# A change to a kernel

A Trainium2 kernel in raw Bass. Each change is traced through the code before it is run; then its result is given, and at the end why.

## The inputs

From the reference program:

~~~python
kernel_name = 'mk_audio_tower_d1_tok_audfeat256_r4_7dd29d'
~~~

The reference program's inputs, by name, type and shape:

~~~text
x: float32 [16, 256, 64]
L0_tok_w: float32 [5, 1, 64]
L0_tok_b: float32 [64]
L0_tok_gamma: float32 [64]
L0_tok_beta: float32 [64]
L0_tok_alpha: float32 [64]
L0_attn_wqv_w: float32 [1536, 64]
L0_attn_wqv_b: float32 [1536]
L0_attn_wk: float32 [8, 64]
L0_attn_fanin_w: float32 [64, 64]
L0_attn_fanin_b: float32 [64]
L0_ffn_router_w1: float32 [64, 32]
L0_ffn_router_b1: float32 [32]
L0_ffn_router_w2: float32 [32, 6]
L0_ffn_router_b2: float32 [6]
L0_ffn_expert_w1: float32 [6, 64, 64]
L0_ffn_expert_b1: float32 [6, 64]
L0_ffn_expert_w2: float32 [6, 64, 64]
L0_ffn_expert_b2: float32 [6, 64]
L0_ffn_expert_w3: float32 [6, 64, 64]
L0_ffn_expert_b3: float32 [6, 64]
~~~

## The kernel

This version passes the check below. Parts that the changes do not touch are left out, as marked.

~~~python
from contextlib import ExitStack
# ... lines 2 to 7 stand in the diff
NB, T_IN, C = 16, 256, 64
TAPS = 5
T = T_IN // 2
NH = 8
P = 128
BG = 2
NG = NB // BG
GC = BG * T
TQ = 4
# ... lines 17 to 50 stand in the diff
        tmp = sb("tmp", [P, NB, C])
        tmp2 = sb("tmp2", [P, NB, C])
        small = sb("small", [P, 8, NB])
        ones = sb("ones", [P, P])
        XT = sb("XT", [P, NB, T])
        x_now = sb("x_now", [P, BG, T])
        x_next = sb("x_next", [P, BG, T])
        neg_x = sb("neg_x", [P, NB, NJ, TQ])
        neg_xw = sb("neg_xw", [P, NB, NH])
# ... lines 60 to 62 left out
        wk8 = sb("wk8", [P, NH])
# ... lines 64 to 66 left out
        qn = sb("qn", [P, NH, BG, T])
# ... lines 68 to 72 left out
        den1 = sb("den1", [P, NH, BG])
        rden = sb("rden", [P, NH, BG])
        OT = sb("OT", [P, NG, T])
# ... lines 76 to 83 stand in the diff
        ident = cst("ident")
        wq = cst("wq").rearrange("p (m n) -> p m n", m=4)
# ... lines 86 to 107 stand in the diff
        neg_x_ready = sem("neg_x_ready")
        xw_psum, xw_ready = sem("xw_psum"), sem("xw_ready")
        base_ready = sem("base_ready")
        x_copied = sem("x_copied")
        qp_ready = sem("qp_ready")
        q_ready = sem("q_ready")
        vp_ready, v_ready = sem("vp_ready"), sem("v_ready")
        win_ready = sem("win_ready")
        dve_half, act_half = sem("dve_half"), sem("act_half")
        half_free = sem("half_free")
        e_ready = sem("e_ready")
        norm_step = sem("norm_step")
# ... lines 120 to 128 stand in the diff
        h2c_ready = sem("h2c_ready")
        y_psum, result_ready, stored = sem("y_psum"), sem("result_ready"), sem("stored")
# ... lines 131 to 152 stand in the diff
            def step(ins):
                steps[0] += 1
                ins.then_inc(pool_step, 1)
                pool.wait_ge(pool_step, steps[0])
            step(nc.gpsimd.memset(ones[:], 1.0))
            step(nc.gpsimd.memset(hot[:], 0.0))
            pool.wait_ge(wk_ready, 1)
            step(nc.gpsimd.tensor_copy(hot[0:C, :, 30], abs_wk[0:C, :]))
# ... lines 161 to 167 stand in the diff
            def group(G, last):
                pool.wait_ge(vp_ready, G * BG + BG)
                flat = XT[:].rearrange("p b t -> p (b t)")
# ... lines 171 to 175 left out
                with pool.Fori(0, NJ // 2) as J:
                    for half in range(2):
                        pool.wait_ge(half_free, G * NHALF + J * 2 + (half + 1))
                        nc.gpsimd.tensor_copy(window[:, half, :, :],
                                              hot[:, :, bass.ds(J * -4 + (30 - 2 * half), 32)]).then_inc(win_ready, 1)
            pool.wait_ge(xt_ready, 4)
# ... lines 182 to 187 stand in the diff
                :, bass.ds(G * (BG * NJ * TQ) + J * (2 * TQ) + (b * NJ * TQ + half * TQ + g), 1)]
            if engine is nc.scalar:
                return nc.scalar.activation(dst, qn[:, :, b, :], ACT.Relu, bias=minus_x)
            return nc.vector.tensor_scalar(dst, qn[:, :, b, :], minus_x, 0.0, ALU.add, ALU.max)
# ... lines 192 to 198 stand in the diff
            act.wait_ge(act_in, 2)
            nc.scalar.activation(small[:, 2, :], small[:, 1, :], ACT.Sqrt).then_inc(act_out, 1)
            act.wait_ge(act_in, 3)
            nc.scalar.activation(tmp2[:], tmp[:], ACT.Relu).then_inc(act_out, 1)
            act.wait_ge(act_in, 4)
            nc.scalar.activation(tmp2[:], tmp[:], ACT.Square).then_inc(act_out, 1)
# ... lines 205 to 210 left out
            def group(G, last):
# ... lines 212 to 219 left out
                for k in range(BANKS):
                    for hd in range(HEADS_PER_BANK * k, HEADS_PER_BANK * (k + 1)):
                        for b in range(BG):
                            e = nc.scalar.activation(
                                A[:, hd, b, :], R[:, hd, b * T:(b + 1) * T], ACT.Exp, scale=-0.25,
                                bias=neg_xw[:].rearrange("p b h -> p (b h)")[:, bass.ds(G * (BG * NH) + (b * NH + hd), 1)],
                                accum_out=den[:, hd, b:b + 1])
                    e.then_inc(e_ready, 1)
                for k in range(BANKS):
                    act.wait_ge(tp_ready, G * BANKS + (k + 1))
                    nc.scalar.activation(AT[:, 2 * k:2 * k + 2, :, :],
                                         ps[:, 4 + k % 2, :].rearrange("p (h b t) -> p h b t", h=2, b=BG),
                                         ACT.Copy).then_inc(at_ready, 1)
            act.wait_ge(xw_ready, 1)
            nc.scalar.activation(small[:, 7, :], small[:, 5, :], ACT.Exp, scale=0.0)
            act.wait_ge(neg_x_ready, 8)
            with act.Fori(0, NG - 1) as G:
# ... lines 237 to 275 stand in the diff
            def step(ins):
                steps[0] += 1
                ins.then_inc(dve_step, 1)
                dve.wait_ge(dve_step, steps[0])
            def over_c(ap):
                return ap.unsqueeze(2).to_broadcast([P, NB, C])
            def over_b(ap):
                return ap.unsqueeze(1).to_broadcast([P, NB, C])
            dve.wait_ge(const_loaded, 16)
            step(nc.vector.tensor_scalar(inv_wk[:], cst("wk"), -1.0, None, ALU.mult))
            step(nc.vector.tensor_tensor(abs_wk[:], cst("wk"), inv_wk[:], ALU.max))
            step(nc.vector.tensor_scalar(abs_wk[:], abs_wk[:], TINY, None, ALU.max))
            step(nc.vector.tensor_scalar(sgn_wk[:], cst("wk"), 0.0, 2.0, ALU.is_ge, ALU.mult))
            step(nc.vector.tensor_scalar(sgn_wk[:], sgn_wk[:], -1.0, None, ALU.add))
# ... lines 290 to 311 stand in the diff
                dve.wait_ge(act_out, turn)
                step(nc.vector.reciprocal(small[:, 3, :], small[:, 2, :]))
                step(nc.vector.tensor_tensor(small[:, 3, :], small[:, 3, :], small[:, 1, :], ALU.mult))
# ... lines 315 to 327 stand in the diff
                step(nc.vector.tensor_reduce(small[:, 0, :], source, AX.X, ALU.add))
                step(nc.vector.tensor_scalar(small[:, 4, :], small[:, 0, :], 1.0 / C, None, ALU.mult))
                nc.vector.tensor_tensor(tmp[:], source, over_c(small[:, 4, :]), ALU.subtract).then_inc(act_in, 1)
                dve.wait_ge(act_out, turn)
# ... lines 332 to 350 stand in the diff
                    for bank in range(2):
                        for k in range(2):
                            hd = 4 * bank + 2 * turn + k
                            ins = nc.vector.tensor_scalar(
                                qn[:, hd, :, :],
# ... lines 356 to 370 stand in the diff
                for b in range(BG):
                    dve.wait_ge(vp_ready, G * BG + (BG + b + 1))
                    nc.vector.tensor_tensor(V[:, b, :, :], ps[:, 4 + 2 * b:6 + 2 * b, :],
                                            rw("bv").rearrange("p (d n) -> p d n", d=2), ALU.add).then_inc(v_ready, 1)
                for k in range(BANKS):
# ... lines 376 to 381 left out
                    nc.vector.tensor_tensor(A[:, hs, :, :], A[:, hs, :, :],
                                            rden[:, hs, :].unsqueeze(3).to_broadcast([P, HEADS_PER_BANK, BG, T]),
                                            ALU.mult).then_inc(a_ready, 1)
            def save_o(G):
                dve.wait_ge(o_done, G + 1)
# ... lines 387 to 413 stand in the diff
            step(nc.vector.tensor_tensor(rt[:, 4], ps[:, 6, 0:NB * NE].rearrange("p (b e) -> p b e", e=NE),
# ... lines 415 to 425 stand in the diff
            step(nc.vector.tensor_tensor(rank6[:, 0], other, mine, ALU.is_equal))
            step(nc.vector.tensor_tensor(rank6[:, 0], rank6[:, 0], lower, ALU.mult))
            step(nc.vector.tensor_tensor(rank6[:, 1], other, mine, ALU.is_gt))
# ... lines 429 to 477 stand in the diff
                        for half in range(2):
                            rows = slice(C * half, C * half + C)
                            ins = nc.tensor.matmul(ps[:, 4 + 2 * turn + half, k * GC:(k + 1) * GC],
# ... lines 481 to 489 left out
            def group(G, last):
# ... lines 491 to 527 left out
                for k in range(BANKS):
                    pe.wait_ge(at_ready, G * BANKS + (k + 1))
                    for hd in range(HEADS_PER_BANK * k, HEADS_PER_BANK * (k + 1)):
                        for d in range(2):
                            for b in range(BG):
                                attn = (AT, A)[d]
                                ins = nc.tensor.matmul(ps[C * b:C * b + C, 6, 0:T],
                                                       V[:, b, d, hd * C:(hd + 1) * C], attn[:, hd, b, :],
                                                       start=(hd == 0 and d == 0), stop=(hd == NH - 1 and d == 1),
                                                       skip_group_check=True)
# ... lines 538 to 665 stand in the diff
    arrays = _pack(inputs)
    nc = _bacc.Bacc("TRN2", target_bir_lowering=False, num_devices=1)
# ... lines 668 to 672 left out
~~~

## The check

Each version is built for the chip and then run in the instruction-level simulator with its race detector on. The run must end, and the outputs must be finite and agree with the reference within bounds. A version can fail by a data race, a semaphore race, a deadlock, NaN or inf, wrong values, a read of memory that it has not written, or a refusal by the build. The simulator fills memory that was never written with NaN and refuses most reads of bytes that still belong to an earlier tile.

## Change 1, to the kernel above

~~~diff
--- before.py
+++ after.py
@@ -2,6 +2,7 @@
 import concourse.bass as bass
 from concourse import mybir
 F32 = mybir.dt.float32
+BF16 = mybir.dt.bfloat16
 ALU = mybir.AluOpType
 ACT = mybir.ActivationFunctionType
 AX = mybir.AxisListType
@@ -17,34 +18,45 @@
 NJ = 32 // 2
 HEADS_PER_BANK = 512 // GC
 NE, RH = 6, 32
-NP = NE // 2
 TINY = 1e-30
 CONV_EPS, LN_EPS = 1e-3, 1e-5
-CHUNK_B = 4
+X_ROWS = T_IN + 4
+LOAD_G = 2
+GH = NG // 2
+PARTS = 3
+CK = PARTS * BG * NE
 COLS = {}
-_at = 0
-for _name, _n in [("ident", P), ("wq", 4 * 2 * C), ("wv", NH * C), ("wk", NH), ("bq", NH), ("fan", P),
-                  ("w1", NE * C), ("w2", NP * P), ("w3", NP * C), ("rw1", RH), ("rw2", NE), ("b1", NP),
-                  ("b2", NP), ("rb1", 1), ("b3", C), ("pick", NP * P)]:
-    COLS[_name] = (_at, _at + _n)
-    _at += _n
-NCOLS = _at
+for _names in ([("ident", P), ("conv_w", TAPS), ("wk", NH), ("bq", NH), ("wq", 4 * 2 * C), ("wv", NH * C)],
+               [("fan", P), ("rw1", BG * RH), ("rw2", BG * NE), ("rb1", 1), ("b1", NE), ("b2", NE), ("b3", P),
+                ("w1", NE * P), ("w2", NE * P), ("w3", NE * P), ("pick", NE * P)]):
+    _at = 0
+    for _name, _n in _names:
+        COLS[_name] = (len(_names) > 6, _at, _at + _n)
+        _at += _n
+    if len(_names) > 6:
+        NCOLS2 = _at
+    else:
+        NCOLS = _at
 ROWS = {}
 _at = 0
-for _name, _n in [("conv_w", TAPS * C), ("conv_b", C), ("gamma", C), ("beta", C), ("alpha", C), ("fan_b", C),
+for _name, _n in [("conv_b", 2 * C), ("gamma", C), ("beta", C), ("alpha", C), ("fan_b", C),
                   ("bv", 2 * NH * C), ("rb2", NE), ("lower", NE * NE)]:
     ROWS[_name] = (_at, _at + _n)
     _at += _n
 NROWS = _at
-def build(nc, x_pad, cols, rows, out):
+def build(nc, x_t, cols, cols2, rows, out):
     with ExitStack() as ctx:
         def sb(name, shape):
             return ctx.enter_context(nc.sbuf_tensor(name, shape, F32))
         def sem(name):
             return ctx.enter_context(nc.semaphore(name))
-        const = sb("const", [P, NCOLS])
+        const = [sb("const", [P, NCOLS]), sb("const2", [P, NCOLS2])]
         row = sb("row", [P, NROWS])
-        x5 = sb("x5", [P, NB, TAPS, C])
+        xc = sb("xc", [P, NG, X_ROWS])
+        conv = sb("conv", [P, TAPS, P])
+        pick_b = ctx.enter_context(nc.sbuf_tensor("pick_b", [P, NE * P], BF16))
+        part_b = ctx.enter_context(nc.sbuf_tensor("part_b", [P, NB * NE], BF16))
+        cwT_b = ctx.enter_context(nc.sbuf_tensor("cwT_b", [P, NG, T], BF16))
         h = sb("h", [P, NB, C])
         base = sb("base", [P, NB, C])
         xn2x = sb("xn2x", [P, NB, 2, C])
@@ -76,8 +88,8 @@
         ps = ctx.enter_context(nc.psum_tensor("ps", [P, 8, 512], F32))
         R = ps[:, 0:4, :].rearrange("p k (h n) -> p (k h) n", n=GC)
         def cst(name):
-            a, b = COLS[name]
-            return const[:, a:b]
+            k, a, b = COLS[name]
+            return const[k][:, a:b]
         def rw(name):
             a, b = ROWS[name]
             return row[:, a:b]
@@ -86,22 +98,24 @@
         wv = cst("wv")
         Dt = D[:, 0, :, :].rearrange("p g n -> p (g n)")
         Du = D[:, 1, :, :].rearrange("p g n -> p (g n)")
-        gate = Dt[:, 0:1024]
+        gate = Dt[:, 0:1024].rearrange("p (g t) -> p g t", g=NG)
         yT = Dt[:, 1024:2048].rearrange("p (g t) -> p g t", g=NG)
         X2T = Dt[:, 2048:3072].rearrange("p (g t) -> p g t", g=NG)
-        rhT = Dt[:, 3072:5120].rearrange("p (i g t) -> p i g t", i=2, g=NG)
-        cwT = Dt[:, 5120:7168].rearrange("p (i g t) -> p i g t", i=2, g=NG)
+        rhT = Dt[:, 3072:4096].rearrange("p (g t) -> p g t", g=NG)
+        cwT = Dt[:, 4096:5120].rearrange("p (g t) -> p g t", g=NG)
+        cw = Dt[:, 5120:5120 + NG * CK].rearrange("p (g k n) -> p g k n", g=NG, k=PARTS)
         H1 = Du[:, 0:1024].rearrange("p (k n) -> p k n", k=2)
         H2 = Du[:, 1024:2048].rearrange("p (k n) -> p k n", k=2)
         H2c = Du[:, 2048:3072].rearrange("p (k n) -> p k n", k=2)
         result = Du[:, 3072:4096].rearrange("p (b c) -> p b c", b=NB)
         rt = Du[:, 4096:4096 + 8 * 96].rearrange("p (k b e) -> p k b e", k=8, e=NE)
         rank6 = Du[:, 5120:5120 + 2 * 576].rearrange("p (k b e f) -> p k b e f", k=2, b=NB, e=NE)
-        const_loaded, rows_loaded = sem("const_loaded"), sem("rows_loaded")
-        x_loaded = [sem(f"x_loaded{i}") for i in range(NB // CHUNK_B)]
+        const_loaded, const2_loaded, rows_loaded = sem("const_loaded"), sem("const2_loaded"), sem("rows_loaded")
+        x_loaded = [sem(f"x_loaded{i}") for i in range(NG // LOAD_G)]
         dve_step = sem("dve_step")
         pool_step = sem("pool_step")
         wk_ready = sem("wk_ready")
+        conv_ready, conv_done = sem("conv_ready"), sem("conv_done")
         stat_ready, stat_summed = sem("stat_ready"), sem("stat_summed")
         act_in, act_out = sem("act_in"), sem("act_out")
         xn_ready, xt_psum, xt_ready = sem("xn_ready"), sem("xt_psum"), sem("xt_ready")
@@ -120,9 +134,11 @@
         a_ready = sem("a_ready")
         tp_ready, at_ready = sem("tp_ready"), sem("at_ready")
         o_done, o_saved = sem("o_done"), sem("o_saved")
+        gate_ready, centred, squared = sem("gate_ready"), sem("centred"), sem("squared")
         y_ready, fan_done = sem("y_ready"), sem("fan_done")
         x2_ready, x2t_psum, x2t_ready = sem("x2_ready"), sem("x2t_psum"), sem("x2t_ready")
         rh_psum, rh_ready, logit_psum = sem("rh_psum"), sem("rh_ready"), sem("logit_psum")
+        pick_ready = sem("pick_ready")
         cw_ready, cwt_psum, cwt_ready = sem("cw_ready"), sem("cwt_psum"), sem("cwt_ready")
         h1_psum, h1_ready = sem("h1_psum"), sem("h1_ready")
         h2_psum, h2_ready = sem("h2_psum"), sem("h2_ready")
@@ -131,22 +147,21 @@
         NHALF = 2 * NJ // 2
         BANKS = 4
         ACT_PIECES = ((0, 1), (2, 1), (3, 1))
-        CHUNKS = [(i, g) for g in range(0, NG, CHUNK_B) for i in range(2)]
-        UNITS = [(n, p) for n in range(len(CHUNKS)) for p in range(NP)]
+        UNITS = [(n, e) for n in range(2) for e in range(NE)]
+        def bs(n):
+            return slice(n * NB // 2, (n + 1) * NB // 2)
         block = ctx.enter_context(nc.Block())
         @block.sync
         def _(sp):
-            for k in range(NB // CHUNK_B):
-                b = slice(k * CHUNK_B, (k + 1) * CHUNK_B)
-                for first, n in ((0, 2), (2, 2), (4, 1)):
-                    src = x_pad[b, first:first + T_IN, :].rearrange("b (t r) c -> t b r c", r=2)[:, :, 0:n, :]
-                    sp.dma_start(x5[:, b, first:first + n, :], src).then_inc(x_loaded[k], 16)
-            for n, (i, g) in enumerate(CHUNKS):
+            for k in range(NG // LOAD_G):
+                g = slice(k * LOAD_G, (k + 1) * LOAD_G)
+                sp.dma_start(xc[:, g, :], x_t[:, g, :]).then_inc(x_loaded[k], 16)
+            sp.dma_start(const[1][:], cols2).then_inc(const2_loaded, 16)
+            for n in range(2):
                 sp.wait_ge(result_ready, n + 1)
-                view = out.rearrange("(g i) t c -> i t g c", i=2)[i, :, g:g + CHUNK_B, :]
-                mine = result.rearrange("p (g i) c -> p i g c", i=2)[:, i, g:g + CHUNK_B, :]
-                sp.dma_start(view, mine).then_inc(stored, 16)
-            sp.wait_ge(stored, 16 * len(CHUNKS))
+                b = slice(n * NB // 2, (n + 1) * NB // 2)
+                sp.dma_start(out[b].rearrange("b t c -> t b c"), result[:, b, :]).then_inc(stored, 16)
+            sp.wait_ge(stored, 32)
         @block.gpsimd
         def _(pool):
             steps = [0]
@@ -161,7 +176,7 @@
             step(nc.gpsimd.tensor_copy(hot[C:P, :, 31], abs_wk[C:P, :]))
             step(nc.gpsimd.tensor_scalar(start_w[:], abs_wk[:].unsqueeze(2).to_broadcast([P, NH, P]), -0.25, None,
                                          ALU.mult))
-            pool.wait_ge(xn_ready, 1)
+            pool.wait_ge(xn_ready, 4)
             step(nc.gpsimd.tensor_tensor(base[:], h[:], xn2x[:, :, 0, :], ALU.add))
             nc.gpsimd.tensor_tensor(base[:], base[:], rw("fan_b").unsqueeze(1).to_broadcast([P, NB, C]),
                                     ALU.add).then_inc(base_ready, 1)
@@ -182,6 +197,8 @@
             with pool.Fori(0, NG - 1) as G:
                 group(G, False)
             group(NG - 1, True)
+            pool.wait_ge(const2_loaded, 16)
+            nc.gpsimd.tensor_copy(pick_b[:], cst("pick")).then_inc(pick_ready, 1)
         def relu_piece(engine, G, J, half, g, b):
             dst = D[:, half, g, :].rearrange("p (h b t) -> p h b t", h=NH, b=BG)[:, :, b, :]
             minus_x = neg_x[:].rearrange("p b j g -> p (b j g)")[
@@ -192,7 +209,7 @@
         PIECES = [(g, b) for g in range(TQ) for b in range(BG)]
         @block.scalar
         def _(act):
-            act.dma_start(const[:], cols).then_inc(const_loaded, 16)
+            act.dma_start(const[0][:], cols).then_inc(const_loaded, 16)
             act.dma_start(row[:], rows.partition_broadcast(P)).then_inc(rows_loaded, 16)
             act.wait_ge(act_in, 1)
             nc.scalar.activation(tmp2[:], tmp[:], ACT.Square).then_inc(act_out, 1)
@@ -237,39 +254,47 @@
                 group(G, False)
             group(NG - 1, True)
             act.wait_ge(o_saved, NG)
-            nc.scalar.activation(gate, OT[:].rearrange("p g t -> p (g t)"), ACT.Exp, scale=-1.702).then_inc(act_out, 1)
+            for n in range(2):
+                gs = slice(n * GH, (n + 1) * GH)
+                nc.scalar.activation(gate[:, gs, :], OT[:, gs, :], ACT.Sigmoid, scale=1.702).then_inc(gate_ready, 1)
+            for n in range(2):
+                act.wait_ge(centred, n + 1)
+                nc.scalar.activation(tmp2[:, bs(n), :], tmp[:, bs(n), :], ACT.Square).then_inc(squared, 1)
             act.wait_ge(act_in, 6)
-            nc.scalar.activation(tmp2[:], tmp[:], ACT.Square).then_inc(act_out, 1)
+            nc.scalar.activation(small[:, 2, :], small[:, 1, :], ACT.Sqrt).then_inc(act_out, 1)
+            act.wait_ge(act_in, 6)
+            nc.scalar.activation(small[:, 7, :], small[:, 1, :], ACT.Exp, scale=0.0)
+            for n in range(2):
+                act.wait_ge(x2t_psum, n + 1)
+                nc.scalar.activation(X2T[:, n * GH:(n + 1) * GH, :],
+                                     ps[:, 2 + n, :].rearrange("p (g t) -> p g t", g=GH), ACT.Copy).then_inc(x2t_ready, 1)
+            for n in range(2):
+                act.wait_ge(rh_psum, n + 1)
+                nc.scalar.activation(rhT[0:BG * RH, n * GH:(n + 1) * GH, :],
+                                     ps[0:BG * RH, 4 + n, :].rearrange("p (g t) -> p g t", g=GH),
+                                     ACT.Relu, bias=cst("rb1")[0:BG * RH, :]).then_inc(rh_ready, 1)
             act.wait_ge(act_in, 7)
-            nc.scalar.activation(small[:, 2, :], small[:, 1, :], ACT.Sqrt).then_inc(act_out, 1)
-            for k in range(2):
-                act.wait_ge(x2t_psum, k + 1)
-                nc.scalar.activation(X2T[:, 4 * k:4 * k + 4, :],
-                                     ps[:, k, :].rearrange("p (g t) -> p g t", g=4), ACT.Copy).then_inc(x2t_ready, 1)
-            for n, (i, g) in enumerate(CHUNKS):
-                act.wait_ge(rh_psum, n + 1)
-                nc.scalar.activation(rhT[0:RH, i, g:g + CHUNK_B, :],
-                                     ps[0:RH, 2 + n, :].rearrange("p (g t) -> p g t", g=CHUNK_B),
-                                     ACT.Relu, bias=cst("rb1")[0:RH, :]).then_inc(rh_ready, 1)
+            nc.scalar.activation(rt[:, 1], rt[:, 0], ACT.Exp).then_inc(act_out, 1)
             act.wait_ge(act_in, 8)
-            nc.scalar.activation(rt[:, 1], rt[:, 0], ACT.Exp).then_inc(act_out, 1)
-            act.wait_ge(act_in, 9)
             nc.scalar.activation(rt[:, 3], rt[:, 2], ACT.Exp).then_inc(act_out, 1)
-            for k in range(4):
-                act.wait_ge(cwt_psum, k + 1)
-                nc.scalar.activation(cwT[0:NE, :, :, :].rearrange("p i g t -> p (i g t)")[:, 512 * k:512 * k + 512],
-                                     ps[0:NE, k, :], ACT.Copy).then_inc(cwt_ready, 1)
-            for u, (n, p) in enumerate(UNITS):
+            for u, (n, e) in enumerate(UNITS):
                 act.wait_ge(h1_psum, u + 1)
                 if u >= 2:
                     act.wait_ge(h2_psum, u - 1)
                 nc.scalar.activation(H1[:, u % 2, :], ps[:, u % 2, :], ACT.Relu,
-                                     bias=cst("b1")[:, p:p + 1]).then_inc(h1_ready, 1)
+                                     bias=cst("b1")[:, e:e + 1]).then_inc(h1_ready, 1)
+                if u == 0:
+                    for m in range(2):
+                        gs = slice(m * GH, (m + 1) * GH)
+                        act.wait_ge(cwt_psum, m + 1)
+                        src = ps[0:CK, 6 + m, :].rearrange("p (g t) -> p g t", g=GH)
+                        nc.scalar.activation(cwT_b[0:CK, gs, :], src, ACT.Copy).then_inc(cwt_ready, 1)
+                        nc.scalar.activation(cwT[0:CK, gs, :], src, ACT.Copy).then_inc(cwt_ready, 1)
                 act.wait_ge(h2_psum, u + 1)
                 if u >= 2:
                     act.wait_ge(h2c_ready, u - 1)
                 nc.scalar.activation(H2[:, u % 2, :], ps[:, 2 + u % 2, :], ACT.Relu,
-                                     bias=cst("b2")[:, p:p + 1]).then_inc(h2_ready, 1)
+                                     bias=cst("b2")[:, e:e + 1]).then_inc(h2_ready, 1)
         @block.vector
         def _(dve):
             steps = [0]
@@ -290,22 +315,20 @@
             step(nc.vector.reciprocal(inv_wk[:], abs_wk[:]))
             step(nc.vector.tensor_tensor(inv_wk[:], inv_wk[:], sgn_wk[:], ALU.mult))
             nc.vector.tensor_scalar(wk8[:], abs_wk[:], -0.125, None, ALU.mult).then_inc(wk_ready, 1)
-            dve.wait_ge(rows_loaded, 16)
-            for k in range(NB // CHUNK_B):
-                b = slice(k * CHUNK_B, (k + 1) * CHUNK_B)
-                dve.wait_ge(x_loaded[k], 48)
-                flat = x5[:, b, :, :].rearrange("p b k c -> p b (k c)")
-                step(nc.vector.tensor_tensor(flat, flat, rw("conv_w").unsqueeze(1).to_broadcast([P, CHUNK_B, TAPS * C]),
-                                             ALU.mult))
-                step(nc.vector.tensor_reduce(tmp[:, b, :], x5[:, b, :, :].rearrange("p b k c -> p b c k"),
-                                             AX.X, ALU.add))
-            step(nc.vector.tensor_tensor(tmp[:], tmp[:], over_b(rw("conv_b")), ALU.add))
-            nc.vector.tensor_reduce(small[:, 0, :], tmp[:], AX.X, ALU.add).then_inc(stat_ready, 1)
+            for k in range(TAPS):
+                ins = nc.vector.tensor_scalar(conv[:, k, :], ident, cst("conv_w")[:, k:k + 1], None, ALU.mult)
+            ins.then_inc(conv_ready, 1)
+            y = ps[:, 0:2, :].rearrange("p k n -> p (k n)").rearrange("p (b c) -> p b c", b=NB)
+            for k in range(2):
+                dve.wait_ge(conv_done, k + 1)
+                red = nc.vector.tensor_reduce(small[:, 0, bs(k)], y[:, bs(k), :], AX.X, ALU.add)
+            red.then_inc(stat_ready, 1)
             dve.wait_ge(stat_summed, 1)
-            step(nc.vector.tensor_scalar(small[:, 3, :], ps[:, 0, 0:NB], 1.0 / (T * C), None, ALU.mult))
-            nc.vector.tensor_tensor(tmp[:], tmp[:], over_c(small[:, 3, :]), ALU.subtract).then_inc(act_in, 1)
+            step(nc.vector.tensor_scalar(small[:, 3, :], ps[:, 2, 0:NB], 1.0 / (T * C), None, ALU.mult))
+            nc.vector.tensor_tensor(tmp[:], y, over_c(small[:, 3, :]), ALU.subtract).then_inc(act_in, 1)
             dve.wait_ge(act_out, 1)
             nc.vector.tensor_reduce(small[:, 0, :], tmp2[:], AX.X, ALU.add).then_inc(stat_ready, 1)
+            dve.wait_ge(rows_loaded, 16)
             dve.wait_ge(stat_summed, 2)
             def root(source, scale, eps, turn):
                 nc.vector.tensor_scalar(small[:, 1, :], source, scale, eps, ALU.mult, ALU.add).then_inc(act_in, 1)
@@ -315,13 +338,13 @@
                 step(nc.vector.tensor_tensor(small[:, 3, :], small[:, 3, :], small[:, 2, :], ALU.add))
                 step(nc.vector.tensor_scalar(small[:, 3, :], small[:, 3, :], 0.5, None, ALU.mult))
                 step(nc.vector.reciprocal(small[:, 5, :], small[:, 3, :]))
-            root(ps[:, 0, NB:2 * NB], 1.0 / (T * C), CONV_EPS, 2)
+            root(ps[:, 2, NB:2 * NB], 1.0 / (T * C), CONV_EPS, 2)
             step(nc.vector.tensor_tensor(h[:], over_b(rw("gamma")), over_c(small[:, 5, :]), ALU.mult))
             step(nc.vector.tensor_tensor(tmp[:], tmp[:], h[:], ALU.mult))
-            step(nc.vector.tensor_tensor(tmp[:], tmp[:], over_b(rw("beta")), ALU.add))
-            nc.vector.tensor_scalar(h[:], tmp[:], 0.0, None, ALU.min).then_inc(act_in, 1)
+            nc.vector.tensor_tensor(tmp[:], tmp[:], over_b(rw("beta")), ALU.add).then_inc(act_in, 1)
             dve.wait_ge(act_in, 3)
-            step(nc.vector.tensor_tensor(h[:], h[:], over_b(rw("alpha")), ALU.mult))
+            step(nc.vector.scalar_tensor_tensor(out=h[:], in0=tmp[:], scalar=0.0, in1=over_b(rw("alpha")),
+                                                op0=ALU.min, op1=ALU.mult))
             dve.wait_ge(act_out, 3)
             step(nc.vector.tensor_tensor(h[:], h[:], tmp2[:], ALU.add))
             def layer_norm(source, turn):
@@ -332,19 +355,19 @@
                 step(nc.vector.tensor_reduce(small[:, 0, :], tmp2[:], AX.X, ALU.add))
                 root(small[:, 0, :], 1.0 / C, LN_EPS, turn + 1)
             layer_norm(h[:], 4)
-            nc.vector.tensor_tensor(xn2x[:, :, 0, :], tmp[:], over_c(small[:, 5, :]), ALU.mult)
-            nc.vector.tensor_tensor(xn2x[:, :, 1, :], tmp[:], over_c(small[:, 5, :]), ALU.mult).then_inc(xn_ready, 1)
+            for k in range(4):
+                b = slice(4 * k, 4 * k + 4)
+                for i in range(2):
+                    ins = nc.vector.tensor_tensor(xn2x[:, b, i, :], tmp[:, b, :],
+                                                  small[:, 5, b].unsqueeze(2).to_broadcast([P, 4, C]), ALU.mult)
+                ins.then_inc(xn_ready, 1)
             for k in range(4):
                 dve.wait_ge(xt_ready, k + 1)
                 for parity in range(2):
                     half = slice(C * parity, C * parity + C)
                     src = XT[half, 4 * k:4 * k + 4, :].rearrange("p b (g j i) -> p i b j g", g=TQ, i=2)[:, parity, :, :, :]
-                    for b in range(4):
-                        ins = nc.vector.tensor_scalar(neg_x[half, 4 * k + b, :, :], src[:, b, :, :], -1.0, None,
-                                                      ALU.mult)
-                    ins.then_inc(neg_x_ready, 1)
-            dve.wait_ge(xw_psum, 1)
-            nc.vector.tensor_copy(neg_xw[:], ps[:, 4, 0:NB * NH].rearrange("p (b h) -> p b h", b=NB)).then_inc(xw_ready, 1)
+                    nc.vector.tensor_scalar(neg_x[half, 4 * k:4 * k + 4, :, :], src, -1.0, None,
+                                            ALU.mult).then_inc(neg_x_ready, 1)
             def save_q(G):
                 for turn in range(2):
                     dve.wait_ge(qp_ready, G * 2 + (turn + 1))
@@ -356,15 +379,16 @@
                                 ps[:, 4 + 2 * turn + bank, k * GC:(k + 1) * GC].rearrange("p (b t) -> p b t", b=BG),
                                 cst("bq")[:, hd:hd + 1], inv_wk[:, hd:hd + 1], ALU.add, ALU.mult)
                     ins.then_inc(q_ready, 1)
+            def pieces(G, J):
+                for half in range(2):
+                    dve.wait_ge(half_free, G * NHALF + J * 2 + (half + 1))
+                    for g, b in PIECES:
+                        if (g, b) not in ACT_PIECES:
+                            piece = relu_piece(nc.vector, G, J, half, g, b)
+                    piece.then_inc(dve_half, 1)
             def group(G, last):
-                with dve.Fori(0, NJ // 2) as J:
-                    dve.wait_ge(q_ready, G * 2 + 2)
-                    for half in range(2):
-                        dve.wait_ge(half_free, G * NHALF + J * 2 + (half + 1))
-                        for g, b in PIECES:
-                            if (g, b) not in ACT_PIECES:
-                                piece = relu_piece(nc.vector, G, J, half, g, b)
-                        piece.then_inc(dve_half, 1)
+                with dve.Fori(1, NJ // 2) as J:
+                    pieces(G, J)
                 if not last:
                     dve.wait_ge(act_half, G * NHALF + NHALF)
                     save_q(G + 1)
@@ -387,27 +411,39 @@
                 nc.vector.tensor_copy(OT[:].rearrange("p g t -> p (g t)")[:, bass.ds(G * T, T)],
                                       ps[:, 6, 0:T]).then_inc(o_saved, 1)
             save_q(0)
+            dve.wait_ge(xw_psum, 1)
+            nc.vector.tensor_copy(neg_xw[:], ps[:, 4, 0:NB * NH].rearrange("p (b h) -> p b h", b=NB)).then_inc(xw_ready, 1)
+            pieces(0, 0)
             with dve.Fori(0, NG - 1) as G:
                 group(G, False)
+                dve.wait_ge(q_ready, G * 2 + 4)
+                pieces(G + 1, 0)
                 save_o(G)
             group(NG - 1, True)
             save_o(NG - 1)
-            dve.wait_ge(act_out, 6)
-            step(nc.vector.tensor_scalar(gate, gate, 1.0, None, ALU.add))
-            step(nc.vector.reciprocal(gate, gate))
-            nc.vector.tensor_tensor(yT, OT[:], gate.rearrange("p (g t) -> p g t", g=NG), ALU.mult).then_inc(y_ready, 1)
+            for n in range(2):
+                gs = slice(n * GH, (n + 1) * GH)
+                dve.wait_ge(gate_ready, n + 1)
+                nc.vector.tensor_tensor(yT[:, gs, :], OT[:, gs, :], gate[:, gs, :], ALU.mult).then_inc(y_ready, 1)
             dve.wait_ge(base_ready, 1)
-            dve.wait_ge(fan_done, 1)
-            step(nc.vector.tensor_tensor(h[:].rearrange("p b c -> p (b c)").rearrange("p (k n) -> p k n", k=2),
-                                         base[:].rearrange("p b c -> p (b c)").rearrange("p (k n) -> p k n", k=2),
-                                         ps[:, 0:2, :], ALU.add))
+            for n in range(2):
+                dve.wait_ge(fan_done, n + 1)
+                step(nc.vector.tensor_tensor(h[:, bs(n), :], base[:, bs(n), :],
+                                             ps[:, n, :].rearrange("p (b c) -> p b c", b=NB // 2), ALU.add))
             step(nc.vector.tensor_reduce(small[:, 0, :], h[:], AX.X, ALU.add))
             step(nc.vector.tensor_scalar(small[:, 4, :], small[:, 0, :], 1.0 / C, None, ALU.mult))
-            nc.vector.tensor_tensor(tmp[:], h[:], over_c(small[:, 4, :]), ALU.subtract).then_inc(act_in, 1)
-            dve.wait_ge(act_out, 7)
-            step(nc.vector.tensor_reduce(small[:, 0, :], tmp2[:], AX.X, ALU.add))
-            root(small[:, 0, :], 1.0 / C, LN_EPS, 8)
-            nc.vector.tensor_tensor(tmp[:], tmp[:], over_c(small[:, 5, :]), ALU.mult).then_inc(x2_ready, 1)
+            for n in range(2):
+                nc.vector.tensor_tensor(tmp[:, bs(n), :], h[:, bs(n), :],
+                                        small[:, 4, bs(n)].unsqueeze(2).to_broadcast([P, NB // 2, C]),
+                                        ALU.subtract).then_inc(centred, 1)
+            for n in range(2):
+                dve.wait_ge(squared, n + 1)
+                step(nc.vector.tensor_reduce(small[:, 0, bs(n)], tmp2[:, bs(n), :], AX.X, ALU.add))
+            root(small[:, 0, :], 1.0 / C, LN_EPS, 6)
+            for n in range(2):
+                nc.vector.tensor_tensor(tmp[:, bs(n), :], tmp[:, bs(n), :],
+                                        small[:, 5, bs(n)].unsqueeze(2).to_broadcast([P, NB // 2, C]),
+                                        ALU.mult).then_inc(x2_ready, 1)
             def over_e(ap):
                 return ap.unsqueeze(2).to_broadcast([P, NB, NE])
             dve.wait_ge(logit_psum, 1)
@@ -415,11 +451,11 @@
                                          rw("rb2").unsqueeze(1).to_broadcast([P, NB, NE]), ALU.add))
             step(nc.vector.tensor_reduce(small[:, 6, :], rt[:, 4], AX.X, ALU.max))
             nc.vector.tensor_tensor(rt[:, 0], rt[:, 4], over_e(small[:, 6, :]), ALU.subtract).then_inc(act_in, 1)
-            dve.wait_ge(act_out, 9)
+            dve.wait_ge(act_out, 7)
             step(nc.vector.tensor_reduce(small[:, 6, :], rt[:, 1], AX.X, ALU.add))
             step(nc.vector.reciprocal(small[:, 7, :], small[:, 6, :]))
             nc.vector.tensor_tensor(rt[:, 2], rt[:, 1], over_e(small[:, 7, :]), ALU.mult).then_inc(act_in, 1)
-            dve.wait_ge(act_in, 9)
+            dve.wait_ge(act_in, 8)
             mine = rt[:, 2].unsqueeze(3).to_broadcast([P, NB, NE, NE])
             other = rt[:, 2].unsqueeze(2).to_broadcast([P, NB, NE, NE])
             lower = rw("lower").rearrange("p (e f) -> p e f", e=NE).unsqueeze(1).to_broadcast([P, NB, NE, NE])
@@ -429,49 +465,59 @@
             step(nc.vector.tensor_tensor(rank6[:, 0], rank6[:, 0], rank6[:, 1], ALU.add))
             step(nc.vector.tensor_reduce(rt[:, 5], rank6[:, 0], AX.X, ALU.add))
             step(nc.vector.tensor_scalar(rt[:, 6], rt[:, 5], 1.5, None, ALU.is_lt))
-            dve.wait_ge(act_out, 10)
+            dve.wait_ge(act_out, 8)
             step(nc.vector.tensor_tensor(rt[:, 6], rt[:, 6], rt[:, 3], ALU.mult))
             step(nc.vector.tensor_reduce(small[:, 6, :], rt[:, 6], AX.X, ALU.add))
             step(nc.vector.reciprocal(small[:, 7, :], small[:, 6, :]))
-            nc.vector.tensor_tensor(rt[:, 7], rt[:, 6], over_e(small[:, 7, :]), ALU.mult).then_inc(cw_ready, 1)
-            def finish_chunk(n):
-                i, g = CHUNKS[n]
-                dve.wait_ge(y_psum, NP * (n + 1))
-                where = slice(g, g + CHUNK_B)
-                nc.vector.tensor_tensor(
-                    result.rearrange("p (g i) c -> p i g c", i=2)[:, i, where, :],
-                    h[:].rearrange("p (g i) c -> p i g c", i=2)[:, i, where, :],
-                    ps[:, 6 + n % 2, 0:CHUNK_B * C].rearrange("p (g c) -> p g c", g=CHUNK_B),
-                    ALU.add).then_inc(result_ready, 1)
-            for u, (n, p) in enumerate(UNITS):
+            step(nc.vector.tensor_tensor(rt[:, 7], rt[:, 6], over_e(small[:, 7, :]), ALU.mult))
+            pair = rt[:, 7].rearrange("p (g i) e -> p g (i e)", i=BG)
+            part = part_b[:].rearrange("p (g n) -> p g n", g=NG)
+            step(nc.vector.tensor_copy(part, pair))
+            step(nc.vector.tensor_copy(cw[:, :, 0, :], part))
+            step(nc.vector.tensor_tensor(pair, pair, cw[:, :, 0, :], ALU.subtract))
+            step(nc.vector.tensor_copy(part, pair))
+            step(nc.vector.tensor_copy(cw[:, :, 1, :], part))
+            nc.vector.tensor_tensor(cw[:, :, 2, :], pair, cw[:, :, 1, :], ALU.subtract).then_inc(cw_ready, 1)
+            for u, (n, e) in enumerate(UNITS):
                 dve.wait_ge(h2_ready, u + 1)
                 if u >= 2:
                     dve.wait_ge(y_psum, u - 1)
                 nc.vector.tensor_tensor(H2c[:, u % 2, :], H2[:, u % 2, :], ps[:, 4 + u % 2, :],
                                         ALU.mult).then_inc(h2c_ready, 1)
-                if p == 0 and n >= 1:
-                    finish_chunk(n - 1)
-            finish_chunk(len(CHUNKS) - 1)
+                if u in (NE + 1, len(UNITS) - 1):
+                    dve.wait_ge(y_psum, NE * (n + 1) if u > NE + 1 else NE)
+                    done = n if u > NE + 1 else 0
+                    nc.vector.tensor_tensor(result[:, bs(done), :], h[:, bs(done), :],
+                                            ps[:, 6 + done, :].rearrange("p (b c) -> p b c", b=NB // 2),
+                                            ALU.add).then_inc(result_ready, 1)
         @block.tensor
         def _(pe):
             pe.sem_inc(half_free, 2)
             pe.sem_inc(vp_ready, BG)
             pe.wait_ge(pool_step, 1)
+            pe.wait_ge(conv_ready, 1)
+            pe.wait_ge(rows_loaded, 16)
+            for g in range(NG):
+                if g % LOAD_G == 0:
+                    pe.wait_ge(x_loaded[g // LOAD_G], 16)
+                where = ps[:, g // GH, (g % GH) * P:(g % GH + 1) * P]
+                for k in range(TAPS):
+                    nc.tensor.matmul(where, xc[:, g, k:k + T_IN:2], conv[:, k, :],
+                                     start=(k == 0 and g % GH == 0), stop=False, skip_group_check=True)
+                ins = nc.tensor.matmul(where, ones[0:1, :], rw("conv_b")[0:1, :], start=False, stop=True,
+                                       skip_group_check=True)
+                if g % GH == GH - 1:
+                    ins.then_inc(conv_done, 1)
             for k in range(2):
                 pe.wait_ge(stat_ready, k + 1)
-                nc.tensor.matmul(ps[:, 0, k * NB:(k + 1) * NB], ones[:], small[:, 0, :], start=(k == 0), stop=True,
+                nc.tensor.matmul(ps[:, 2, k * NB:(k + 1) * NB], ones[:], small[:, 0, :], start=(k == 0), stop=True,
                                  skip_group_check=True).then_inc(stat_summed, 1)
-            pe.wait_ge(xn_ready, 1)
             for b in range(NB):
+                pe.wait_ge(xn_ready, b // 4 + 1)
                 ins = nc.tensor.transpose(ps[:, b // 4, (b % 4) * T:(b % 4 + 1) * T],
                                           xn2x[:, b, :, :].rearrange("p i c -> p (i c)"), ident)
                 if b % 4 == 3:
                     ins.then_inc(xt_psum, 1)
-            pe.wait_ge(xt_ready, 4)
-            for b in range(NB):
-                ins = nc.tensor.matmul(ps[:, 4, b * NH:(b + 1) * NH], XT[0:C, b, :], wk8[0:C, :],
-                                       start=(b == 0), stop=True, skip_group_check=True)
-            ins.then_inc(xw_psum, 1)
             def project_q(x):
                 for turn in range(2):
                     for k in range(2):
@@ -538,128 +584,135 @@
                 ins.then_inc(o_done, 1)
                 if not last:
                     pe.wait_ge(o_saved, G + 1)
-            pe.wait_ge(xw_ready, 1)
+            pe.wait_ge(xt_ready, 1)
             project_q(XT[:, 0:BG, :])
+            pe.wait_ge(q_ready, 1)
+            pe.wait_ge(xt_ready, 4)
+            for b in range(NB):
+                ins = nc.tensor.matmul(ps[:, 4, b * NH:(b + 1) * NH], XT[0:C, b, :], wk8[0:C, :],
+                                       start=(b == 0), stop=True, skip_group_check=True)
+            ins.then_inc(xw_psum, 1)
             pe.wait_ge(pool_step, 5)
             start_distances(0)
+            pe.wait_ge(xw_ready, 1)
             with pe.Fori(0, NG - 1) as G:
                 group(G, False)
             group(NG - 1, True)
-            pe.wait_ge(y_ready, 1)
+            pe.wait_ge(const2_loaded, 16)
+            for n in range(2):
+                pe.wait_ge(y_ready, n + 1)
+                for g in range(GH):
+                    ins = nc.tensor.matmul(ps[:, n, g * P:(g + 1) * P], yT[:, n * GH + g, :], cst("fan"),
+                                           start=(g == 0), stop=True, skip_group_check=True)
+                ins.then_inc(fan_done, 1)
+            for n in range(2):
+                pe.wait_ge(x2_ready, n + 1)
+                for g in range(GH):
+                    b = BG * (n * GH + g)
+                    ins = nc.tensor.transpose(ps[:, 2 + n, g * P:(g + 1) * P],
+                                              tmp[:, b:b + BG, :].rearrange("p b c -> p (b c)"), ident)
+                ins.then_inc(x2t_psum, 1)
+            for n in range(2):
+                pe.wait_ge(x2t_ready, n + 1)
+                nc.tensor.matmul(ps[0:BG * RH, 4 + n, :], cst("rw1"), X2T[:, n * GH:(n + 1) * GH, :],
+                                 start=True, stop=True).then_inc(rh_psum, 1)
             for g in range(NG):
-                ins = nc.tensor.matmul(ps[:, g // 4, (g % 4) * P:(g % 4 + 1) * P], yT[:, g, :], cst("fan"),
-                                       start=(g % 4 == 0), stop=True, skip_group_check=True)
-            ins.then_inc(fan_done, 1)
-            pe.wait_ge(x2_ready, 1)
-            for g in range(NG):
-                ins = nc.tensor.transpose(ps[:, g // 4, (g % 4) * P:(g % 4 + 1) * P],
-                                          tmp[:, BG * g:BG * g + BG, :].rearrange("p b c -> p (b c)"), ident)
-                if g % 4 == 3:
-                    ins.then_inc(x2t_psum, 1)
-            for n, (i, g) in enumerate(CHUNKS):
-                pe.wait_ge(x2t_ready, g // 4 + 1)
-                half = slice(C * i, C * i + C)
-                nc.tensor.matmul(ps[0:RH, 2 + n, :], cst("rw1")[half, :], X2T[half, g:g + CHUNK_B, :],
-                                 start=True, stop=True).then_inc(rh_psum, 1)
-            for b in range(NB):
-                g, i = b // 2, b % 2
-                pe.wait_ge(rh_ready, (g // 4) * 2 + i + 1)
-                ins = nc.tensor.matmul(ps[:, 6, b * NE:(b + 1) * NE], rhT[0:RH, i, g, :], cst("rw2")[0:RH, :],
-                                       start=(b == 0), stop=True, skip_group_check=True)
+                pe.wait_ge(rh_ready, g // GH + 1)
+                ins = nc.tensor.matmul(ps[:, 6, g * BG * NE:(g + 1) * BG * NE], rhT[0:BG * RH, g, :],
+                                       cst("rw2")[0:BG * RH, :], start=(g == 0), stop=True, skip_group_check=True)
             ins.then_inc(logit_psum, 1)
-            pe.wait_ge(cw_ready, 1)
-            for i in range(2):
-                for g in range(NG):
-                    n = i * NG + g
-                    ins = nc.tensor.transpose(ps[0:NE, n // 4, (n % 4) * T:(n % 4 + 1) * T], rt[:, 7, 2 * g + i, :], ident)
-                    if n % 4 == 3:
-                        ins.then_inc(cwt_psum, 1)
-            pe.wait_ge(cwt_ready, 4)
             def first_layer(u):
-                n, p = UNITS[u]
-                i, g = CHUNKS[n]
-                half = slice(C * i, C * i + C)
+                n, e = UNITS[u]
                 if u >= 2:
                     pe.wait_ge(h1_ready, u - 1)
-                nc.tensor.matmul(ps[:, u % 2, :], cst("w1")[half, p * P:(p + 1) * P], X2T[half, g:g + CHUNK_B, :],
+                nc.tensor.matmul(ps[:, u % 2, :], cst("w1")[:, e * P:(e + 1) * P], X2T[:, n * GH:(n + 1) * GH, :],
                                  start=True, stop=True).then_inc(h1_psum, 1)
             def second_layer(u):
-                n, p = UNITS[u]
-                i, g = CHUNKS[n]
+                n, e = UNITS[u]
                 if u >= 2:
                     pe.wait_ge(h2c_ready, u - 1)
-                nc.tensor.matmul(ps[:, 4 + u % 2, :], cst("pick")[0:NE, p * P:(p + 1) * P],
-                                 cwT[0:NE, i, g:g + CHUNK_B, :], start=True, stop=True)
+                nc.tensor.matmul(ps[:, 4 + u % 2, :], pick_b[0:CK, e * P:(e + 1) * P],
+                                 cwT_b[0:CK, n * GH:(n + 1) * GH, :], start=True, stop=True)
                 pe.wait_ge(h1_ready, u + 1)
-                nc.tensor.matmul(ps[:, 2 + u % 2, :], cst("w2")[:, p * P:(p + 1) * P], H1[:, u % 2, :],
+                nc.tensor.matmul(ps[:, 2 + u % 2, :], cst("w2")[:, e * P:(e + 1) * P], H1[:, u % 2, :],
                                  start=True, stop=True).then_inc(h2_psum, 1)
             def third_layer(u):
-                n, p = UNITS[u]
-                i, g = CHUNKS[n]
-                if p == 0 and n >= 2:
-                    pe.wait_ge(result_ready, n - 1)
-                if p == 0:
-                    for k in range(CHUNK_B):
-                        nc.tensor.matmul(ps[:, 6 + n % 2, k * C:(k + 1) * C], cwT[0:NE, i, g + k, :],
-                                         cst("b3")[0:NE, :], start=(k == 0), stop=False, skip_group_check=True)
+                n, e = UNITS[u]
+                if e == 0:
+                    for g in range(GH):
+                        nc.tensor.matmul(ps[:, 6 + n, g * P:(g + 1) * P], cwT[0:CK, n * GH + g, :],
+                                         cst("b3")[0:CK, :], start=(g == 0), stop=False, skip_group_check=True)
                 pe.wait_ge(h2c_ready, u + 1)
-                for k in range(CHUNK_B):
-                    ins = nc.tensor.matmul(ps[:, 6 + n % 2, k * C:(k + 1) * C], H2c[:, u % 2, k * T:(k + 1) * T],
-                                           cst("w3")[:, p * C:(p + 1) * C], start=False, stop=(p == NP - 1),
+                for g in range(GH):
+                    ins = nc.tensor.matmul(ps[:, 6 + n, g * P:(g + 1) * P], H2c[:, u % 2, g * T:(g + 1) * T],
+                                           cst("w3")[:, e * P:(e + 1) * P], start=False, stop=(e == NE - 1),
                                            skip_group_check=True)
                 ins.then_inc(y_psum, 1)
-            for u in range(len(UNITS) + 2):
+            first_layer(0)
+            first_layer(1)
+            pe.wait_ge(cw_ready, 1)
+            for g in range(NG):
+                ins = nc.tensor.transpose(ps[0:CK, 6 + g // GH, (g % GH) * T:(g % GH + 1) * T],
+                                          cw[:, g, :, :].rearrange("p k n -> p (k n)"), ident)
+                if g % GH == GH - 1:
+                    ins.then_inc(cwt_psum, 1)
+            pe.wait_ge(cwt_ready, 4)
+            pe.wait_ge(pick_ready, 1)
+            for u in range(len(UNITS) + 1):
                 if u < len(UNITS):
-                    first_layer(u)
-                if 1 <= u <= len(UNITS):
-                    second_layer(u - 1)
-                if u >= 2:
-                    third_layer(u - 2)
+                    if u >= 1 and u + 1 < len(UNITS):
+                        first_layer(u + 1)
+                    second_layer(u)
+                if u >= 1:
+                    third_layer(u - 1)
 def _pack(inputs):
     import numpy as np
     g = {k: np.asarray(v) for k, v in inputs.items()}
     dt = g["x"].dtype
-    x_pad = np.zeros((NB, T_IN + 4, C), dt)
-    x_pad[:, 1:T_IN + 1] = g["x"]
+    x_t = np.zeros((BG, C, NG, X_ROWS), dt)
+    x_t[:, :, :, 1:T_IN + 1] = g["x"].reshape(NG, BG, T_IN, C).transpose(1, 3, 0, 2)
+    packed = [np.zeros((P, NCOLS), dt), np.zeros((P, NCOLS2), dt)]
+    def put(name, rows, value):
+        k, a, b = COLS[name]
+        packed[k][rows, a:b] = value.reshape(value.shape[0], -1)
+    def put_block(name, rows, n, i, value):
+        k, a, _ = COLS[name]
+        a += BG * value.shape[1] * n + value.shape[1] * i
+        packed[k][rows, a:a + value.shape[1]] = value
     wqv_t = g["L0_attn_wqv_w"].T
-    cols = np.zeros((P, NCOLS), dt)
-    def put(name, rows, value):
-        a, b = COLS[name]
-        cols[rows, a:b] = value.reshape(value.shape[0], -1)
-    put("ident", slice(0, P), np.eye(P, dtype=dt))
     q_t = wqv_t[:, :NH * C].reshape(C, NH, 1, C)
     q_t = np.concatenate([q_t, q_t], axis=2)
     v_t = wqv_t[:, NH * C:]
-    bq = g["L0_attn_wqv_b"][:NH * C].reshape(NH, C).T
-    fan_t = g["L0_attn_fanin_w"].T
-    w1 = g["L0_ffn_expert_w1"].transpose(1, 0, 2)
-    for i in range(2):
+    put("ident", slice(0, P), np.eye(P, dtype=dt))
+    for i in range(BG):
         rows = slice(C * i, C * i + C)
+        put("conv_w", rows, g["L0_tok_w"].reshape(TAPS, C).T)
+        put("wk", rows, g["L0_attn_wk"].T)
+        put("bq", rows, g["L0_attn_wqv_b"][:NH * C].reshape(NH, C).T)
         put("wq", rows, q_t[:, 4 * i:4 * i + 4])
         put("wv", rows, v_t[:, NH * C * i:NH * C * (i + 1)])
-        put("wk", rows, g["L0_attn_wk"].T)
-        put("bq", rows, bq)
-        put("w1", rows, w1)
-        put("rw1", rows, g["L0_ffn_router_w1"])
-        put("w3", rows, g["L0_ffn_expert_w3"][i::2].transpose(1, 0, 2))
-        put("b1", rows, g["L0_ffn_expert_b1"][i::2].T)
-        put("b2", rows, g["L0_ffn_expert_b2"][i::2].T)
-        a = COLS["fan"][0] + C * i
-        cols[rows, a:a + C] = fan_t
-        for p in range(NP):
-            a = COLS["w2"][0] + p * P + C * i
-            cols[rows, a:a + C] = g["L0_ffn_expert_w2"][2 * p + i]
-            a = COLS["pick"][0] + p * P + C * i
-            cols[2 * p + i, a:a + C] = 1
-    put("rw2", slice(0, RH), g["L0_ffn_router_w2"])
-    put("rb1", slice(0, RH), g["L0_ffn_router_b1"].reshape(RH, 1))
-    put("b3", slice(0, NE), g["L0_ffn_expert_b3"])
+        put("b1", rows, g["L0_ffn_expert_b1"].T)
+        put("b2", rows, g["L0_ffn_expert_b2"].T)
+        put("rb1", slice(RH * i, RH * i + RH), g["L0_ffn_router_b1"].reshape(RH, 1))
+        put_block("fan", rows, 0, i, g["L0_attn_fanin_w"].T)
+        put_block("rw1", rows, 0, i, g["L0_ffn_router_w1"])
+        put_block("rw2", slice(RH * i, RH * i + RH), 0, i, g["L0_ffn_router_w2"])
+        for e in range(NE):
+            put_block("w1", rows, e, i, g["L0_ffn_expert_w1"][e])
+            put_block("w2", rows, e, i, g["L0_ffn_expert_w2"][e])
+            put_block("w3", rows, e, i, g["L0_ffn_expert_w3"][e])
+            for part in range(PARTS):
+                one = (part * BG + i) * NE + e
+                put_block("pick", slice(one, one + 1), e, i, np.ones((1, C), dt))
+        for part in range(PARTS):
+            put_block("b3", slice((part * BG + i) * NE, (part * BG + i + 1) * NE), 0, i, g["L0_ffn_expert_b3"])
     lower = np.tril(np.ones((NE, NE), dt), -1)
-    parts = {"conv_w": g["L0_tok_w"], "conv_b": g["L0_tok_b"], "gamma": g["L0_tok_gamma"], "beta": g["L0_tok_beta"],
+    conv_b = g["L0_tok_b"]
+    parts = {"conv_b": np.concatenate([conv_b, conv_b]), "gamma": g["L0_tok_gamma"], "beta": g["L0_tok_beta"],
              "alpha": g["L0_tok_alpha"], "fan_b": g["L0_attn_fanin_b"], "bv": g["L0_attn_wqv_b"][NH * C:],
              "rb2": g["L0_ffn_router_b2"], "lower": lower}
     rows = np.concatenate([parts[name].reshape(-1) for name in ROWS]).reshape(NROWS)
-    return {"x_pad": x_pad, "cols": cols, "rows": rows}
+    return {"x_t": x_t.reshape(P, NG, X_ROWS), "cols": packed[0], "cols2": packed[1], "rows": rows}
 def kernel(**inputs):
     import concourse.bacc as _bacc
     from concourse.bass_utils import run_bass_kernel_spmd as _run
~~~

### Trace

1. The hunks in order.
   - Constants: `const` splits in two; `xc`, `conv`, `pick_b`, `part_b` and `cwT_b` are new, and `x5` goes.
   - Views of `D`: `rhT`, `cwT` and `cw` move.
   - Semaphores: `const2_loaded`, `conv_ready`, `conv_done`, `gate_ready`, `centred`, `squared` and `pick_ready` are new.
   - SP: x loads by pairs of groups, and two stores.
   - Pool: waits `xn_ready` 4 and adds the `pick_b` cast.
   - ACT: sigmoid gate, halves, renumbered `act_in`/`act_out`, `cwT` copies after the first H1.
   - DVE: convolution read from PSUM banks 0-1, statistics in bank 2, `xn2x` in four parts, whole-slice `neg_x`, `neg_xw` moved after `save_q(0)`, `pieces` hoisted, bf16 parts.
   - PE: convolution matmuls, xw matmul moved after `project_q`, block-diagonal experts.
   - `_pack`: the new layouts.

2. Convolution. `xc[:, g, k:k+T_IN:2]` at k=4 covers 4..258, inside 260 rows. Each output is 128x128 at `(g % GH) * P`; g=0..3 fill bank 0 and g=4..7 bank 1. `start` is set only at g=0 and g=4 with k=0. By the Trainium skill on PSUM, that clears the bits of the whole bank, so later columns overwrite first and then add. `ones` is covered by `pool_step` 1, the bias row by `rows_loaded`, `conv` by `conv_ready`, and `xc` by `x_loaded`. Column g*128+i*64 is batch 2g+i, which matches `y`. This closes.

3. Statistics. DVE reduces bank k after `conv_done` k+1, and bank 2 holds the sums. `small[:, 0, :]` is rewritten only after `stat_summed` 1. `tmp` is written from `y` before any transpose overwrites banks 0-1, since those wait on `xn_ready`. `act_in` reaches 3 after beta, and `dve.wait_ge(act_in, 3)` is a self-wait before `scalar_tensor_tensor` reads `tmp`. This closes.

4. `xn2x`: four increments; PE waits `b // 4 + 1` (1 at b=0, 2 at b=4, 4 at b=15); pool waits 4. `neg_x`: three free dimensions (b step 128, j step 2, g step 32), as many as `rank6` already uses; 4 k by 2 parities gives 8, matching ACT's `neg_x_ready` 8. This closes as far as the printed lines go.

5. Reordered start. PE projects q of group 0 after `xt_ready` 1 and waits `q_ready` 1. It then writes xw into bank 4. DVE turn 0 reads banks 4 and 5 and turn 1 reads 6 and 7, so bank 4 is free at `q_ready` 1. DVE runs `neg_x`, `save_q(0)`, then waits `xw_psum`; none of these waits forms a cycle. PE waits `xw_ready` before the loop reuses bank 4. `start_distances` is left out.

6. Who orders `qn` before the first pieces? The old loop had `dve.wait_ge(q_ready, G * 2 + 2)` before every piece. For group 0 the DVE queue is now:
   - `save_q(0)`, turn 0: heads 0, 1, 4, 5, then `q_ready` = 1;
   - turn 1: heads 2, 3, 6, 7, then `q_ready` = 2;
   - `dve.wait_ge(xw_psum, 1)` and the `neg_xw` copy;
   - `pieces(0, 0)`, waiting `half_free` 1 and 2.

   `relu_piece` reads `qn[:, :, b, :]`, which is all eight heads.

7. Can `half_free` or `xw_psum` stand in? `pe.sem_inc(half_free, 2)` at the start of PE meets both `half_free` waits and says nothing about q. `xw_psum` comes from PE after `pe.wait_ge(q_ready, 1)`, which orders turn 0 and everything earlier on DVE, `neg_x` included. It does not order turn 1. No wait for `q_ready` 2 stands between the writes of heads 2, 3, 6, 7 and the first reads. The Trainium skill on VectorE says queue order and the drain do not make a same-engine read-after-write safe, and that a semaphore is needed. It also says one intervening DVE op removed the stale read as measured; the `neg_xw` copy is such an op, so the chip may be right. A detector that orders by semaphores has no edge, however. The kernel self-waits elsewhere through `step`, `act_in` 3 and `act_in` 8.

8. The loop body does wait: `dve.wait_ge(q_ready, G * 2 + 4)` before `pieces(G + 1, 0)`, so G=0 needs 4, G=3 needs 10 and G=6 needs 16, each equal to 2(G+1)+2. The first group alone lacks its counterpart. Later `half_free` for `pieces(G + 1, 0)` asks 16(G+1)+1 and +2, within 2+16(G+1).

9. Tail counts. The gate uses its own semaphore, so `act_out` goes 5, 6 (sqrt), 7, 8; `act_in` 6, 7, 8 agree. `centred` and `squared` pair by halves. `h` is rewritten only after `base_ready`. ACT reads `rb1`, `b1` and `b2` after `rh_psum` or later, which follow PE's wait for `const2_loaded`.

10. Experts. `first_layer(0)` and `(1)` use banks 0-1 after `h` has read them. The `cwT` transposes use banks 6-7 after the logits are read, and `cwt_ready` 4 precedes `third_layer(0)`. At u=1 PE issues first(2), second(1), third(0); at u=6 first(7), second(6), third(5); at u=12 third(11). DVE at u=7 waits `y_psum` 6, and at u=11 waits 12, which third(11) reaches once `h2c_ready` is 12. No cycle appears.

11. Values and legality. Logit column g*12+i*6+e matches `rb2`. `b3` and `pick` use row (part*2+i)*6+e, matching `cw`. Both operands of the pick matmul are bf16. DVE products take one PSUM input. Space: `xc` 8320, `conv` 2560, bf16 tiles 3776, constants +7364, rows -1024, `x5` -20480, net +516 bytes per partition. The full total cannot be formed because declarations are left out.

12. Weighing. The one open place is step 7: `pieces(0, 0)` reads `qn` heads 2, 3, 6, 7 with no wait on their `q_ready` 2. The missing edge does not depend on the schedule, and it comes early. The doubt is whether the detector credits the intervening copy. The forecast is a data race on `qn`.

Verdict before the run: it fails with a data race (chance of passing: 36 in 100).

### Result

The version failed with a data race.

~~~text
RaceCondition: Single-core race (core 0)
READ(qn) without proper synchronization with prior op WRITE(qn) which is DVE instruction #60, but this READ is only synchronized with DVE instructions through #59.
Prior Instruction I-699 : DVE TensorScalarPtr wait:S[qp_ready]>=2 out=[dt.float32@qn_set+512:[[2048, 128], [1, 256]]] in=[dt.float32@ps_set+3072:[[4096, 128], [1, 256]], dt.float32@const_set+143:[[1173, 128], [1, 1]], dt.float32@inv_wk_set+2:[[8, 128], [1, 1]]] op0=AluOpType.add reverse0=False op1=AluOpType.mult reverse1=False apply_transpose=False is_tensor_scalar_addr=False is_scalar_tensor_tensor=False is_tensor_tensor_scan=False negate_second_output=False 
Current Instruction I-706 : DVE TensorScalarPtr wait:S[half_free]>=1 out=[dt.float32@D_set:[[16384, 128], [256, 8], [1, 128]]] in=[dt.float32@qn_set:[[2048, 128], [256, 8], [1, 128]], dt.float32@neg_x_set:[[1024, 128], [1, 1]], 0] op0=AluOpType.add reverse0=False op1=AluOpType.max reverse1=False apply_transpose=False is_tensor_scalar_addr=False is_scalar_tensor_tensor=False is_tensor_tensor_scan=False negate_second_output=False 
~~~

## Trying a fix

Steps 6 and 7 found this fault. I-699 writes `qn` from offset 512, head 2, in turn 1, under `qp_ready` 2; I-706 is the first piece of `pieces(0, 0)`, reading all eight heads under `half_free` 1. DVE is ordered only through #59, and `q_ready` 2 is missing.

~~~diff
--- before.py
+++ after.py
@@ -414,4 +414,5 @@
             dve.wait_ge(xw_psum, 1)
             nc.vector.tensor_copy(neg_xw[:], ps[:, 4, 0:NB * NH].rearrange("p (b h) -> p b h", b=NB)).then_inc(xw_ready, 1)
+            dve.wait_ge(q_ready, 2)
             pieces(0, 0)
             with dve.Fori(0, NG - 1) as G:
~~~

Turn 1 raises `q_ready` to 2 on its last `qn` write, ahead of this wait in the DVE queue, so the wait is always met and covers all eight heads. It matches `G * 2 + 4` in the loop. No count or space changes. The risk is a second fault hidden behind this early one, in the reordered start, the left-out lines or the expert tail. Chance of passing: 77 in 100.

The patched version passed the check.

The pass confirms the missing edge and shows no second fault that the check sees; the patched version was not run on a chip. The patch cures the fault: `dve.wait_ge(q_ready, 2)` orders turn 1's writes before the first pieces. It gives up only the chance to start those pieces before the last `qn` write completes; the hoist stays. The loop already carries its counterpart, so no other place needs mending.

## Why change 1 failed

The rule that decides is that on VectorE queue order alone does not make a read-after-write safe; it comes from the message and from the Trainium skill on VectorE. Before the change, `dve.wait_ge(q_ready, G * 2 + 2)` at the head of every trip protected these lines.

The failing version was not run on a chip. The `neg_xw` copy stands between the last write and the read, and that page measured one intervening DVE op as removing stale reads, so harm is unlikely but not excluded.

The trace in hindsight. The forecast was right, and steps 6 and 7 decided it. One line of step 1 is wrong, without bearing on the verdict: of the views of `D`, only `cwT` moves, while `rhT` keeps its start at 3072 and halves in length, and `cw` is new. Two numbers were recounted: the space sum of step 11 gives 516, and the 1173 columns of the first constant tile match the message. The result settles the doubt in step 12: the detector does not credit the intervening copy. Step 4 held only as far as the printed lines, `start_distances` in step 5 is left out, and the `half_free` total in step 8 rests on left-out lines.

To carry over. When the first trip of a DVE loop is hoisted out, check that some wait before it still orders the completion of every write it reads; a wait for another engine's semaphore covers only the writes that the increment is itself ordered after, directly or through further waits.
